# A change to a kernel

A Trainium2 kernel in Tile for eight cores. Each change is traced through the code before it is run; then its result is given, and at the end why.

## The inputs

From the reference program:

~~~python
kernel_name = 'mk_vit_tower_d1_tok_img2048_r4_af148f'
~~~

The reference program's inputs, by name, type and shape, before any split over the cores:

~~~text
x: bfloat16 [8, 256, 64, 2]
L0_tok_log_dt: bfloat16 [256]
L0_tok_log_w_real: bfloat16 [256, 64]
L0_tok_w_imag: bfloat16 [256, 64]
L0_attn_w_q: bfloat16 [512, 2048]
L0_attn_w_k: bfloat16 [512, 512]
L0_attn_w_v: bfloat16 [512, 512]
L0_attn_w_o: bfloat16 [2048, 512]
L0_ffn_select_weight: bfloat16 [8, 512, 8]
L0_ffn_select_mean_diff: bfloat16 [8, 512]
L0_ffn_imp_center: bfloat16 [8]
L0_ffn_imp_slope: bfloat16 [8]
L0_ffn_lora_update: bfloat16 [8, 512, 8]
L0_ffn_lora_degen: bfloat16 [8, 512, 8]
L0_ffn_bias_w: bfloat16 [8, 512]
L0_ffn_debias_w: bfloat16 [8, 512]
~~~

## The kernel

This version passes the check below.

~~~python
import numpy as np
import ml_dtypes
import concourse.bass as bass
import concourse.tile as tile
from concourse import mybir
from concourse.libnrt import PhysicalAddress, get_dma_mask_from_physical, logical_to_physical_core_id
BF = mybir.dt.bfloat16
F32 = mybir.dt.float32
ACT = mybir.ActivationFunctionType
ALU = mybir.AluOpType
AX = mybir.AxisListType
ET = mybir.EngineType
MAGIC = 12582912.0
TWO_PI = 6.283185
def input_shard_spec():
    ax = ("core_a", "core_b", "hbm")
    return {
        "x": (None, ax, None, None),
        "L0_tok_log_dt": (ax,),
        "L0_tok_log_w_real": (ax, None),
        "L0_tok_w_imag": (ax, None),
    }
def bc(ap, axis, n):
    ap = ap.unsqueeze(axis)
    shape = list(ap.shape)
    shape[axis] = n
    return ap.broadcast_to(shape)
def host_consts():
    p = np.arange(128)
    ident = np.eye(128, dtype=np.float32)
    mask = np.where(p[None, :] > p[:, None], np.float32(-1e30), np.float32(0.0))
    mask = np.concatenate([np.zeros((128, 128), np.float32), mask], axis=1)
    ones = np.ones((128, 128), np.float32)
    d = p % 64
    inv = 1.0 / 10000.0 ** (np.arange(0, 128, 2, dtype=np.float64) / 128)
    ang = np.arange(256)[None, :] * inv[d][:, None]
    cos, sin = np.cos(ang), np.sin(ang)
    sgn = np.where(p < 64, 1.0, -1.0)[:, None]
    sc = 1.0 / np.sqrt(128.0)
    sin_s = sin * sgn
    blob = np.concatenate([ident, ones, mask, cos * sc, sin_s * sc, cos, sin], axis=1)
    r = p % 2
    ph = np.zeros((128, 6), np.float64)
    ph[:, 0] = np.where(r == 0, 0.25, 0.0)
    ph[:, 1] = np.where(r == 0, 0.5, 0.25)
    ph[:, 2] = 0.25
    ph[:, 3] = 0.0
    ph[:, 4] = np.where(r == 0, 0.25, 0.5)
    ph[:, 5] = np.where(r == 0, 0.5, -0.25)
    lvec = np.concatenate([np.arange(16) * 8.0, np.arange(8), np.arange(4) * 128.0])
    f = np.zeros((128, 64), np.float64)
    f[:, 0:28] = lvec[None, :]
    f[:, 28:34] = ph
    f[:, 34:40] = ph * TWO_PI
    f[:, 40] = 1e-5
    f[:, 41] = np.float64(TWO_PI) * 0.25
    f[:, 42:50] = 2.0 ** (100 - 28 * np.arange(8))[None, :]
    perm = np.zeros((128, 128), np.float32)
    perm[p ^ 1, p] = np.where(r == 0, -1.0, 1.0)
    blob = np.concatenate([ident, perm, blob[:, 128:]], axis=1)
    return blob.astype(ml_dtypes.bfloat16), f.astype(np.float32)
def kernel(tc, ins, outs):
    nc = tc.nc
    out = outs[0]
    V, S, G, T, SY = nc.vector, nc.scalar, nc.gpsimd, nc.tensor, nc.sync
    x, log_dt, lwr, wim = ins["x"], ins["L0_tok_log_dt"], ins["L0_tok_log_w_real"], ins["L0_tok_w_imag"]
    wq, wk, wv, wo = (ins["L0_attn_w_" + c] for c in "qkvo")
    fsel, fmean, fcen, fslo, fupd, fdeg, fbias, fdeb = (
        ins["L0_ffn_" + n] for n in ("select_weight", "select_mean_diff", "imp_center", "imp_slope",
                                     "lora_update", "lora_degen", "bias_w", "debias_w"))
    cb_np, cf_np = host_consts()
    cb_d = nc.inline_tensor(cb_np)
    cf_d = nc.inline_tensor(cf_np)
    groups = [list(range(8))]
    with (
        tc.sbuf_pool(name="w", bufs=1) as wp,
        tc.sbuf_pool(name="wk", bufs=2) as kp,
        tc.sbuf_pool(name="xs", bufs=8) as xp_,
        tc.sbuf_pool(name="pk", bufs=3) as pk,
        tc.sbuf_pool(name="nsp", bufs=3) as nsp,
        tc.psum_pool(name="sc", bufs=4) as psc,
        tc.psum_pool(name="pt", bufs=1) as ppt,
        tc.psum_pool(name="po", bufs=1) as ppo,
        tc.psum_pool(name="acc", bufs=2) as pac,
    ):
        S.preload_act_table_set("natural_log_exp_and_others")
        ldt = wp.tile([32, 1], BF, name="ldt")
        wrw = wp.tile([32, 64], BF, name="wrw")
        wiw = wp.tile([32, 64], BF, name="wiw")
        xt = wp.tile([128, 2, 128], BF, name="xt")
        cf = wp.tile([128, 64], F32, name="cf")
        cb0 = wp.tile([128, 384], BF, name="cb0")
        cb = wp.tile([128, 1280], BF, name="cb")
        SY.dma_start(out=ldt[:], in_=log_dt[:].unsqueeze(1))
        SY.dma_start(out=wrw[:], in_=lwr[:, :])
        SY.dma_start(out=wiw[:], in_=wim[:, :])
        SY.dma_start(out=cf[:], in_=cf_d[:, :])
        SY.dma_start(out=xt[:], in_=x[:, :, :, :].flatten().rearrange("(t p f) -> p t f", t=2, p=128))
        SY.dma_start(out=cb0[:], in_=cb_d[:, 0:384])
        ident, perm, ones = (cb0[:, 128 * i:128 * i + 128] for i in range(3))
        maskb = cb[:, 0:256]
        cosk, sink, cosq, sinq = (cb[:, 256 + 256 * i:512 + 256 * i] for i in range(4))
        eps = cf[:, 40:41]
        wk_s = wp.tile([128, 4, 512], BF, name="wk_s")
        wv_s = wp.tile([128, 4, 512], BF, name="wv_s")
        wq_s = wp.tile([128, 4, 2048], BF, name="wq_s")
        wo_s = wp.tile([128, 16, 512], BF, name="wo_s")
        SY.dma_start(out=wk_s[:], in_=wk.rearrange("(b p) d -> p b d", p=128))
        SY.dma_start(out=cb[:], in_=cb_d[:, 384:1664])
        SY.dma_start(out=wv_s[:], in_=wv.rearrange("(b p) d -> p b d", p=128))
        for i in range(4):
            SY.dma_start(out=wq_s[:, i, :], in_=wq[128 * i:128 * i + 128, :])
        wf = wp.tile([128, 4, 144], BF, name="wf")
        dg = wp.tile([128, 4, 8, 9], BF, name="dg")
        md = wp.tile([24, 512], BF, name="md")
        rhs72 = wp.tile([72, 512], BF, name="rhs72")
        cs = wp.tile([1, 16], BF, name="cs")
        G.memset(wf[:, :, 72:144], 0.0)
        wfs = wf[:, :, 0:64].rearrange("p b (n s) -> p b n s", n=8)
        wfu = wf[:, :, 72:144].rearrange("p b (n s) -> p b n s", n=8)
        SY.dma_start(out=md[0:8, :], in_=fmean[:, :])
        SY.dma_start(out=md[8:16, :], in_=fdeb[:, :])
        SY.dma_start(out=md[16:24, :], in_=fbias[:, :])
        SY.dma_start(out=cs[:, 0:8], in_=fcen[:].unsqueeze(0))
        SY.dma_start(out=cs[:, 8:16], in_=fslo[:].unsqueeze(0))
        with nc.allow_non_contiguous_dma("ffn weights"):
            for b in range(4):
                sl = slice(128 * b, 128 * b + 128)
                SY.dma_start(out=wfs[:, b], in_=fsel[:, sl, :].rearrange("n p s -> p n s"))
                SY.dma_start(out=wfu[:, b, :, 0:8], in_=fupd[:, sl, :].rearrange("n p s -> p n s"))
        mt = wp.tile([128, 4, 24], BF, name="mt")
        pr = wp.tile([128, 4, 144], BF, name="pr")
        csb = wp.tile([128, 24], F32, name="csb")
        kc = wp.tile([128, 144], F32, name="kc")
        wm = wp.tile([128, 144], F32, name="wm")
        wc = wp.tile([128, 4, 144], BF, name="wc")
        order = tc.manual_schedule(engines={ET.PE, ET.DVE, ET.Activation, ET.Pool})
        order.__enter__()
        w1cm = tc.sbuf_pool(name="w1", bufs=1)
        w1 = w1cm.__enter__()
        identf = w1.tile([32, 32], F32, name="identf")
        G.memset(identf[:], 0.0)
        G.affine_select(out=identf[:], in_=identf[:], pattern=[[-1, 32]], compare_op=ALU.not_equal, fill=1.0,
                        base=0, channel_multiplier=1)
        dt_ = w1.tile([32, 1], F32, name="dt_")
        en = w1.tile([32, 64], F32, name="en")
        S.activation(out=dt_[:], in_=ldt[:], func=ACT.Exp)
        S.activation(out=en[:], in_=wrw[:], func=ACT.Exp)
        nat = w1.tile([32, 4, 64, 2], F32, name="nat")
        w2 = w1.tile([32, 64], F32, name="w2")
        w3 = w1.tile([32, 64], F32, name="w3")
        V.tensor_scalar(nat[:, 1], bc(en[:], 2, 2), dt_[:], -1.0, ALU.mult, ALU.mult)
        V.tensor_scalar(nat[:, 0], bc(wiw[:], 2, 2), dt_[:], 1.0 / (2.0 * np.pi), ALU.mult, ALU.mult)
        G.tensor_tensor(w2[:], en[:], en[:], ALU.mult)
        G.tensor_tensor(w3[:], wiw[:], wiw[:], ALU.mult)
        G.tensor_tensor(w2[:], w2[:], w3[:], ALU.add)
        tps = [(psc, "s")] * 4
        tq = w1.tile([128, 4, 32], F32, name="tq")
        def nat_t(i, eng):
            pool_, tag_ = tps[i]
            tp = pool_.tile([128, 32], F32, name=f"tp{i}", tag=tag_)
            T.transpose(tp[:], nat[:, i].rearrange("h n r -> h (n r)"), identf[:])
            if eng is S:
                S.copy(tq[:, i, :], tp[:])
            else:
                eng.tensor_copy(tq[:, i, :], tp[:])
        nat_t(1, V)
        nat_t(0, V)
        lvec = cf[:, 0:28]
        tt = w1.tile([128, 28, 32], F32, name="tt")
        ee = w1.tile([128, 28, 32], BF, name="ee")
        aa = w1.tile([128, 28, 32], F32, name="aa")
        er_t = w1.tile([128, 32], F32, name="er_t")
        er = er_t[:]
        kk = w1.tile([128, 2, 28, 32], F32, name="kk")
        dd = w1.tile([128, 2, 28, 32], F32, name="dd")
        ss = w1.tile([128, 2, 28, 32], BF, name="ss")
        tab = w1.tile([128, 2, 28, 32], BF, name="tab")
        rng = [(0, 16), (0, 16), (16, 24), (16, 24), (24, 28), (24, 28)]
        def scaled(dst, i, lo, hi, eng):
            eng.tensor_tensor(dst[:, lo:hi, :], bc(tq[:, i, :], 1, hi - lo), bc(lvec[:, lo:hi], 2, 32), ALU.mult)
        def trig(*gs):
            for g in gs:
                lo, hi = rng[g]
                V.tensor_scalar(kk[:, g % 2, lo:hi, :], tt[:, lo:hi, :], cf[:, 28 + g:29 + g], MAGIC, ALU.add, ALU.add)
            for g in gs:
                lo, hi = rng[g]
                V.scalar_tensor_tensor(dd[:, g % 2, lo:hi, :], kk[:, g % 2, lo:hi, :], MAGIC, tt[:, lo:hi, :],
                                       ALU.subtract, ALU.subtract)
        def sin(g):
            lo, hi = rng[g]
            return S.activation(out=ss[:, g % 2, lo:hi, :], in_=dd[:, g % 2, lo:hi, :], func=ACT.Sin,
                                scale=-TWO_PI, bias=cf[:, 34 + g:35 + g])
        scaled(tt, 0, 0, 16, V)
        scaled(aa, 1, 16, 28, G)
        scaled(aa, 1, 0, 16, V)
        scaled(tt, 0, 16, 28, G)
        S.activation(out=er, in_=tq[:, 1, :], func=ACT.Exp)
        S.activation(out=w3[:], in_=w2[:], func=ACT.Ln)
        S.activation(out=w2[:], in_=w3[:], func=ACT.Exp, scale=-1.0)
        S.activation(out=ee[:, 16:28, :], in_=aa[:, 16:28, :], func=ACT.Exp)
        S.activation(out=ee[:, 0:16, :], in_=aa[:, 0:16, :], func=ACT.Exp)
        G.tensor_tensor(nat[:, 2], bc(en[:], 2, 2), bc(w2[:], 2, 2), ALU.mult)
        G.tensor_tensor(nat[:, 3], bc(wiw[:], 2, 2), bc(w2[:], 2, 2), ALU.mult)
        trig(0)
        trig(2, 3)
        trig(4, 5)
        sin(0)
        sin(2)
        z1 = w1.tile([128, 6, 32], F32, name="z1")
        S.activation(out=z1[:, 0, :], in_=dd[:, 0, 17, :], func=ACT.Sin, scale=-TWO_PI, bias=cf[:, 36:37])
        sin(3)
        S.activation(out=z1[:, 1, :], in_=dd[:, 1, 17, :], func=ACT.Sin, scale=-TWO_PI)
        nat_t(2, S)
        nat_t(3, S)
        xps = [ppt.tile([128, 256], BF, name="xps0", tag="pt"), psc.tile([128, 256], BF, name="xps1", tag="s")]
        xdup = w1.tile([128, 2, 2, 64, 2], BF, name="xdup")
        xd = w1.tile([128, 2, 256], BF, name="xd")
        xv = xt[:].rearrange("p t (n r) -> p t n r", r=2)
        for comp in range(2):
            G.tensor_copy(xdup[:, comp], bc(xv[:, :, :, comp], 3, 2))
            for ti in range(2):
                T.transpose(xps[comp][:, 128 * ti:128 * ti + 128],
                            xdup[:, comp, ti].rearrange("p n r -> p (n r)"), ident)
        V.tensor_tensor(tab[:, 0, 0:16, :], ss[:, 0, 0:16, :], ee[:, 0:16, :], ALU.mult)
        xvp = ppo.tile([128, 16, 32], F32, name="xvp", tag="po")
        T.matmul(xvp[:], perm, tab[:, 0, 0:16, :], start=True, stop=True)
        V.tensor_tensor(tab[:, :, 16:24, :], ss[:, :, 16:24, :], bc(ee[:, 16:24, :], 1, 2), ALU.mult)
        sin(4)
        sin(5)
        S.copy(tab[:, 1, 0:16, :], xvp[:])
        for comp in range(2):
            S.copy(xd[:, comp, :], xps[comp][:])
        S.preload_act_table_set("natural_log_exp_and_others")
        NQ = 4
        HQ = 32 // NQ
        zab = [[w1.tile([128, 16, 8, HQ], BF, name=f"z{v}{hh}") for hh in range(NQ)] for v in range(2)]
        def zprod(v, hh):
            hs = slice(HQ * hh, HQ * hh + HQ)
            (G if (v, hh) in ((0, 3), (1, 3), (1, 2)) else V).tensor_tensor(zab[v][hh][:], bc(tab[:, v, 0:16, hs], 2, 8), bc(tab[:, v, 16:24, hs], 1, 16), ALU.mult)
        zprod(0, NQ - 1)
        zprod(1, NQ - 1)
        zprod(1, 2)
        V.tensor_tensor(z1[:, 3, :], z1[:, 0, :], er, ALU.mult)
        V.scalar_tensor_tensor(z1[:, 4, :], z1[:, 1, :], 2.0, er, ALU.mult, ALU.mult)
        V.tensor_scalar(z1[:, 3, :], z1[:, 3, :], -1.0, 2.0, ALU.add, ALU.mult)
        zprod(0, 0)
        fr = w1.tile([128, 4, 32], F32, name="fr")
        V.tensor_tensor(fr[:, 0:2, :], bc(z1[:, 3, :], 1, 2), tq[:, 2:4, :], ALU.mult)
        V.tensor_tensor(fr[:, 2:4, :], bc(z1[:, 4, :], 1, 2), tq[:, 2:4, :], ALU.mult)
        V.tensor_tensor(tab[:, :, 24:28, :], ss[:, :, 24:28, :], bc(ee[:, 24:28, :], 1, 2), ALU.mult)
        fq = w1.tile([128, 2, 32], BF, name="fq")
        V.tensor_tensor(fq[:, 0, :], fr[:, 3, :], fr[:, 0, :], ALU.subtract)
        V.scalar_tensor_tensor(fq[:, 1, :], fr[:, 2, :], -1.0, fr[:, 1, :], ALU.mult, ALU.subtract)
        zprod(1, 0)
        g1 = w1.tile([128, 2, 4, 32], BF, name="g1")
        g2 = w1.tile([128, 2, 4, 32], BF, name="g2")
        gg = w1.tile([128, 2, 4, 32], BF, name="gg")
        V.tensor_tensor(g1[:], tab[:, :, 24:28, :], bc(bc(fq[:, 0, :], 1, 4), 1, 2), ALU.mult)
        V.tensor_tensor(g2[:], tab[:, :, 24:28, :], bc(bc(fq[:, 1, :], 1, 4), 1, 2), ALU.mult)
        V.tensor_tensor(gg[:, 0], g1[:, 0], g2[:, 1], ALU.add)
        V.tensor_tensor(gg[:, 1], g1[:, 1], g2[:, 0], ALU.subtract)
        r1 = w1.tile([128, 8, 4, 32], BF, name="r1")
        r2 = w1.tile([128, 8, 4, 32], BF, name="r2")
        xdv = xd[:].rearrange("p k (c h) -> p k c h", c=8)
        send = wp.tile([128, 8, 4, 32], BF, name="send")
        wps = pac.tile([128, 384], F32, name="wps", tag="acc")
        def rprod(hs):
            V.tensor_tensor(r1[:, :, :, hs], bc(xdv[:, 0, :, hs], 2, 4), bc(gg[:, 0, :, hs], 1, 8), ALU.mult)
            V.tensor_tensor(r2[:, :, :, hs], bc(xdv[:, 1, :, hs], 2, 4), bc(gg[:, 1, :, hs], 1, 8), ALU.mult)
            V.tensor_tensor(r1[:, :, :, hs], r1[:, :, :, hs], r2[:, :, :, hs], ALU.add)
        rprod(slice(0, 16))
        zprod(0, 1)
        zprod(1, 1)
        rprod(slice(16, 32))
        zprod(0, 2)
        for hh in (0, 1, 3, 2):
            pool_, tag_ = tps[hh]
            ps = pool_.tile([128, HQ, 32], F32, name=f"s1_{hh}", tag=tag_)
            for h in range(HQ):
                rhs = r1[:, :, :, HQ * hh + h].rearrange("p c b -> p (c b)")
                for v in range(2):
                    T.matmul(ps[:, h, :], zab[v][hh][:, :, :, h].rearrange("p i j -> p (i j)"), rhs,
                             start=(v == 0), stop=(v == 1))
            if hh == 2:
                mps = ppt.tile([128, 4, 24], BF, name="mps", tag="pt")
                for b in range(4):
                    T.transpose(mps[:, b, :], md[:, 128 * b:128 * b + 128], ident[0:24, 0:24])
                V.tensor_scalar(mt[:], mps[:], -1.0, None, ALU.mult)
                for _ in range(5):
                    T.matmul(wps[:], ident, cb0[:], start=True, stop=True)
            S.copy(send[:, :, :, HQ * hh:HQ * hh + HQ], ps[:].rearrange("p h (c b) -> p c b h", c=8))
        order.__exit__(None, None, None)
        w1cm.__exit__(None, None, None)
        xr = wp.tile([128, 8, 128], BF, name="xr")
        with tc.collective(replica_groups=groups, shared_outs=[xr[:]], sems=1) as cc:
            (recv,) = cc.sems
            inc = cc.remote_dma_broadcast_einops(xr[:], send[:].rearrange("p c b h -> p c (b h)"),
                                                 remote_sem=recv, rearrange="R p S f -> S p R f")
            cc.wait_inc(recv, inc, acquire=[xr[:]])
        xrv = xr[:].rearrange("p r (b h) -> p r b h", b=4)
        xrb = xr[:].rearrange("p r (b h) -> p b r h", b=4)
        xm = wp.tile([128, 4, 256], BF, name="xm")
        sq = wp.tile([128, 4, 256], BF, name="sq")
        xc = wp.tile([128, 4, 256], BF, name="xc")
        s1 = psc.tile([128, 256], F32, name="ln_s1", tag="s")
        for b in range(4):
            T.matmul(s1[:], ones, xrv[:, :, b, :], start=(b == 0), stop=(b == 3))
        first = None
        for b in range(4):
            i_ = V.scalar_tensor_tensor(xm[:, b, :].rearrange("p (r h) -> p r h", r=8),
                                        s1[:].rearrange("p (r h) -> p r h", r=8), -1.0 / 512, xrb[:, b],
                                        ALU.mult, ALU.add)
            first = first or i_
            S.activation(out=sq[:, b, :], in_=xm[:, b, :], func=ACT.Square)
        G.tensor_copy(xc[:].rearrange("p b (r h) -> p b r h", r=8), xrb)
        def after_a2a(ins_):
            tc.add_manual_dep(ins_.ins, first.ins.name, mybir.DependencyInfo(
                mybir.DependencyClass.Sync, mybir.DependencyReason.DATA), reason="load behind the exchange")
        for i in range(4):
            after_a2a(SY.dma_start(out=wo_s[:, 4 * i:4 * i + 4, :],
                                   in_=wo[512 * i:512 * i + 512, :].rearrange("(b p) d -> p b d", p=128)))
            with nc.allow_non_contiguous_dma("ffn weights"):
                after_a2a(SY.dma_start(out=dg[:, i, :, 0:8],
                                       in_=fdeg[:, 128 * i:128 * i + 128, :].rearrange("n p s -> p n s")))
        prs = pr[:, :, 0:64].rearrange("p b (n s) -> p b n s", n=8)
        pru = pr[:, :, 72:144].rearrange("p b (n s) -> p b n s", n=8)
        G.tensor_scalar(wf[:, :, 64:72], mt[:, :, 0:8], 2.0, None, ALU.mult)
        for b in range(4):
            G.tensor_tensor(prs[:, b], wfs[:, b], bc(mt[:, b, 0:8], 2, 8), ALU.mult)
            G.tensor_tensor(pru[:, b], wfu[:, b], bc(mt[:, b, 8:16], 2, 9), ALU.mult)
        G.tensor_tensor(pr[:, :, 64:72], mt[:, :, 0:8], mt[:, :, 0:8], ALU.mult)
        lpcm = tc.sbuf_pool(name="late", bufs=1)
        lp = lpcm.__enter__()
        kT = lp.tile([128, 4, 256], BF, name="kT")
        kR = lp.tile([128, 4, 128], BF, name="kR")
        qA = [lp.tile([128, 2, 128], BF, name=f"qA{i}") for i in range(8)]
        qC = [lp.tile([128, 2, 128], BF, name=f"qC{i}") for i in range(8)]
        qB = [lp.tile([128, 2, 128], BF, name=f"qB{i}") for i in range(8)]
        v_s = [lp.tile([128, 512], BF, name=f"v{i}") for i in range(2)]
        def proj_mm(w, col0):
            ps = psc.tile([128, 2, 256], F32, name="pj", tag="s")
            for j in range(2):
                for b in range(4):
                    T.matmul(ps[:, j, :], w[:, b, col0 + 128 * j:col0 + 128 * j + 128], xm[:, b, :],
                             start=(b == 0), stop=(b == 3))
            xs = xp_.tile([128, 2, 256], BF, name="rp_x")
            S.copy(xs[:], ps[:])
            return xs
        order = tc.manual_schedule(engines={ET.PE, ET.DVE, ET.Activation, ET.Pool})
        order.__enter__()
        wps = psc.tile([128, 384], F32, name="wps2", tag="s")
        for _ in range(2):
            T.matmul(wps[:], ident, cb0[:], start=True, stop=True)
        kps0 = psc.tile([128, 2, 256], F32, name="pj", tag="s")
        s2 = psc.tile([128, 256], F32, name="ln_s2", tag="s")
        s2t = ppo.tile([128, 18], F32, name="ln_s2t", tag="po")
        T.matmul(s2t[:, 2:18], ones[0:1, :], cs[:], start=True, stop=True)
        for b in range(4):
            T.matmul(kps0[:, 0, :], wk_s[:, b, 0:128], xm[:, b, :], start=(b == 0), stop=(b == 3))
        for b in range(4):
            T.matmul(s2[:], ones, sq[:, b, :], start=(b == 0), stop=(b == 3))
        for b in range(4):
            T.matmul(kps0[:, 1, :], wk_s[:, b, 128:256], xm[:, b, :], start=(b == 0), stop=(b == 3))
        for i in range(2):
            for b in range(4):
                T.matmul(s2t[:, i:i + 1], sq[:, b, 128 * i:128 * i + 128], ones[:, 0:1], start=(b == 0), stop=(b == 3))
        rs = wp.tile([128, 256], BF, name="rs")
        lnv1 = wp.tile([128, 258], F32, name="lnv1")
        rt = wp.tile([128, 2], F32, name="rt")
        S.activation(out=lnv1[:, 0:256], in_=s2[:], func=ACT.Ln, bias=eps, scale=1.0 / 512)
        S.activation(out=rs[:], in_=lnv1[:, 0:256], func=ACT.Exp, scale=-0.5)
        tbl = wp.tile([128, 4, 256], BF, name="tbl")
        V.tensor_tensor(tbl[:, 0:2], cb[:, 256:768].rearrange("p (k t) -> p k t", k=2), bc(rs[:], 1, 2), ALU.mult)
        xk = [xp_.tile([128, 2, 256], BF, name="rp_x")]
        S.copy(xk[0][:], kps0[:])
        S.activation(out=lnv1[:, 256:258], in_=s2t[:, 0:2], func=ACT.Ln, bias=eps, scale=1.0 / 512)
        S.activation(out=rt[:], in_=lnv1[:, 256:258], func=ACT.Exp, scale=-0.5)
        S.copy(csb[:, 0:16], s2t[:, 2:18])
        G.tensor_tensor(csb[:, 16:24], csb[:, 0:8], csb[:, 8:16], ALU.mult)
        G.tensor_scalar(csb[:, 8:16], csb[:, 8:16], -1.0, None, ALU.mult)
        xq = {}
        def q_mm(g, i):
            ps = psc.tile([128, 2, 256], F32, name="pj", tag="s")
            for j in range(2):
                c0 = 512 * g + 256 * i + 128 * j
                for b in range(4):
                    T.matmul(ps[:, j, :], wq_s[:, b, c0:c0 + 128], xm[:, b, :], start=(b == 0), stop=(b == 3))
            return ps
        def q_evac(g, i, ps):
            xs = xp_.tile([128, 2, 256], BF, name="rp_x")
            S.copy(xs[:], ps[:])
            xq.setdefault(g, []).append(xs)
        def q_half(g, i):
            q_evac(g, i, q_mm(g, i))
        def q_rope(g, i):
            V.tensor_tensor(qA[2 * g + i][:], xq[g][i][:, :, 0:128], bc(tbl[:, 2, 0:128], 1, 2), ALU.mult)
            V.tensor_tensor(qB[2 * g + i][:], xq[g][i][:, :, 0:128], bc(tbl[:, 3, 0:128], 1, 2), ALU.mult)
        tb3 = wp.tile([128, 128], BF, name="tb3")
        def sign_table():
            S.copy(tb3[0:64], tbl[0:64, 3, 128:256])
            S.activation(out=tb3[64:128], in_=tbl[64:128, 3, 128:256], func=ACT.Copy, scale=-1.0)
        tbq = [lp.tile([128, 2, 128], BF, name=f"tbq{i}") for i in range(8)]
        def q1_tb(g, i):
            xs, tb = xq[g][i], tbq[2 * g + i]
            G.tensor_tensor(tb[0:64], xs[64:128, :, 128:256], bc(tb3[64:128], 1, 2), ALU.mult)
            G.tensor_tensor(tb[64:128], xs[0:64, :, 128:256], bc(tb3[0:64], 1, 2), ALU.mult)
        def q1_mul(g, i, eng):
            eng.tensor_tensor(qC[2 * g + i][:], xq[g][i][:, :, 128:256], bc(tbl[:, 2, 128:256], 1, 2), ALU.mult)
        def q1_add(g, i, eng):
            eng.tensor_tensor(qC[2 * g + i][:], qC[2 * g + i][:], tbq[2 * g + i][:], ALU.add)
        def k_rope(g0, n, eng):
            xs, ks = xk[g0 // 2][:, g0 % 2:g0 % 2 + n], slice(g0, g0 + n)
            ta = kp.tile([128, n, 256], BF, name=f"rp_a{n}")
            tb = kp.tile([128, n, 256], BF, name=f"rp_b{n}")
            eng.tensor_tensor(tb[0:64], xs[64:128], bc(tbl[64:128, 1], 1, n), ALU.mult)
            eng.tensor_tensor(tb[64:128], xs[0:64], bc(tbl[0:64, 1], 1, n), ALU.mult)
            eng.tensor_tensor(ta[:], xs, bc(tbl[:, 0], 1, n), ALU.mult)
            V.tensor_tensor(kT[:, ks, :], ta[:], tb[:], ALU.add)
            V.tensor_copy(kR[0:64, ks, :], kT[64:128, ks, 0:128])
            V.tensor_scalar(kR[64:128, ks, :], kT[0:64, ks, 0:128], -1.0, None, ALU.mult)
        def v_proj():
            for i in range(2):
                ps = psc.tile([128, 512], F32, name="pv", tag="s")
                for b in range(4):
                    T.matmul(ps[:], xm[:, b, 128 * i:128 * i + 128], wv_s[:, b, :], start=(b == 0), stop=(b == 3))
                S.activation(out=v_s[i][:], in_=ps[:], func=ACT.Copy, scale=rt[:, i:i + 1])
        oT = lp.tile([128, 16, 256], BF, name="oT")
        fin = []
        class Ffn:
            def __init__(self, t_, h2):
                self.t, self.h2 = t_, h2
                self.ln = kp.tile([128, 8], F32, name="ln")
                self.mv = kp.tile([128, 2], F32, name="mv")
                self.sm = kp.tile([128, 8, 8], F32, name="sm")
                self.gm = kp.tile([128, 6], F32, name="gm")
                self.fs = kp.tile([128, 144], F32, name="fs")
                self.rstd = self.ln[:, 1:2]
            def hb_copy(self):
                self.hb = kp.tile([128, 512], BF, name="hb")
                (S.copy if self.t else V.tensor_copy)(self.hb[:], self.h2[:])
            def stats(self):
                self.st = kp.tile([128, 6], F32, name="st")
                V.bn_stats(self.st[:], self.h2[:])
            def xpose(self):
                self.xp = [psc.tile([128, 256], BF, name="xp0", tag="s"), psc.tile([128, 256], BF, name="xp1", tag="s")]
                for b in range(4):
                    T.transpose(self.xp[b // 2][:, 128 * (b % 2):128 * (b % 2) + 128],
                                self.hb[:, 128 * b:128 * b + 128], ident)
            def ht_copy(self):
                self.hT = kp.tile([128, 512], BF, name="hT")
                S.copy(self.hT[:, 0:256], self.xp[0][:])
                V.tensor_copy(self.hT[:, 256:512], self.xp[1][:])
            def aggr(self):
                V.bn_aggr(self.mv[:], self.st[:])
                S.activation(out=self.ln[:, 0:1], in_=self.mv[:, 1:2], func=ACT.Ln, bias=eps)
                S.activation(out=self.rstd, in_=self.ln[:, 0:1], func=ACT.Exp, scale=-0.5)
            def proj(self):
                self.fp = psc.tile([128, 144], F32, name="fp", tag="s")
                for b in range(4):
                    T.matmul(self.fp[:], self.hT[:, 128 * b:128 * b + 128], wc[:, b, :], start=(b == 0), stop=(b == 3))
            def norms(self):
                ln, rstd = self.ln, self.rstd
                V.scalar_tensor_tensor(ln[:, 2:3], self.mv[:, 1:2], 512.0, rstd, ALU.mult, ALU.mult)
                G.tensor_scalar(ln[:, 4:5], rstd, 1.0, None, ALU.add)
                G.tensor_scalar(ln[:, 5:6], rstd, -1.0, None, ALU.mult)
                G.tensor_tensor(ln[:, 6:7], self.mv[:, 0:1], rstd, ALU.mult)
                G.tensor_tensor(ln[:, 3:4], self.mv[:, 0:1], ln[:, 5:6], ALU.mult)
            def fs_a(self):
                V.scalar_tensor_tensor(self.fs[:, 0:72], self.fp[:, 0:72], self.rstd, kc[:, 0:72], ALU.mult, ALU.add)
                V.tensor_tensor(self.ln[:, 2:3], self.ln[:, 2:3], self.rstd, ALU.mult)
            def gate1(self):
                sm = self.sm
                self.a2 = kp.tile([128, 8, 8], F32, name="a2")
                fsv = self.fs[:, 0:64].rearrange("p (n s) -> p n s", n=8)
                V.tensor_tensor(self.a2[:], fsv, fsv, ALU.mult)
                V.tensor_scalar(sm[:, 1, :], self.fs[:, 64:72], self.ln[:, 2:3], None, ALU.add)
                V.reciprocal(sm[:, 1, :], sm[:, 1, :])
                V.tensor_reduce(sm[:, 0, :], self.a2[:], AX.X, ALU.add)
                V.tensor_tensor(sm[:, 1, :], sm[:, 1, :], csb[:, 8:16], ALU.mult)
            def gate2(self):
                sm = self.sm
                V.tensor_tensor(sm[:, 0, :], sm[:, 0, :], sm[:, 1, :], ALU.mult)
                V.tensor_tensor(sm[:, 0, :], sm[:, 0, :], csb[:, 16:24], ALU.add)
                S.activation(out=sm[:, 2, :], in_=sm[:, 0, :], func=ACT.Exp)
            def fs_b(self):
                V.scalar_tensor_tensor(self.fs[:, 72:144], self.fp[:, 72:144], self.rstd, kc[:, 72:144],
                                       ALU.mult, ALU.add)
            def pick(self):
                sm, gm = self.sm, self.gm
                V.tensor_scalar(sm[:, 2, :], sm[:, 2, :], 1.0, 1e38, ALU.add, ALU.min, accum_out=gm[:, 0:1])
                V.scalar_tensor_tensor(sm[:, 3, :], sm[:, 2, :], gm[:, 0:1], cf[:, 42:50], ALU.is_le, ALU.mult,
                                       accum_out=gm[:, 1:2])
                V.reciprocal(gm[:, 2:3], gm[:, 0:1])
            def masked(self):
                self.mk = kp.tile([128, 8, 9], BF, name="mk")
                V.scalar_tensor_tensor(self.mk[:], bc(self.sm[:, 3, :], 2, 9), self.gm[:, 1:2],
                                       self.fs[:, 72:144].rearrange("p (n s) -> p n s", n=8), ALU.is_ge, ALU.mult)
            def coefs(self):
                gm, ln = self.gm, self.ln
                V.tensor_scalar(gm[:, 4:5], gm[:, 2:3], ln[:, 5:6], ln[:, 4:5], ALU.mult, ALU.add)
                V.tensor_scalar(gm[:, 5:6], gm[:, 2:3], ln[:, 6:7], ln[:, 3:4], ALU.mult, ALU.add)
            def skip(self):
                gm = self.gm
                self.hx = kp.tile([128, 512], F32, name="hx")
                for c in range(self.t + 1):
                    w_ = slice(256 * c, 256 * c + 512 // (self.t + 1))
                    S.activation(out=self.hx[:, w_], in_=self.h2[:, w_], func=ACT.Identity, scale=gm[:, 4:5],
                                 bias=gm[:, 5:6])
            def mk_t(self):
                self.mkp = psc.tile([72, 128], BF, name="mkp", tag="s")
                T.transpose(self.mkp[:], self.mk[:].rearrange("p n s -> p (n s)"), ident)
            def expert(self):
                mkT = kp.tile([72, 128], BF, name="mkT")
                V.tensor_copy(mkT[:], self.mkp[:])
                self.yp = []
                for c in range(self.t + 1):
                    w_ = slice(256 * c, 256 * c + 512 // (self.t + 1))
                    yp = psc.tile([128, 512 // (self.t + 1)], F32, name="yp", tag="s")
                    T.matmul(yp[:], mkT[:], rhs72[:, w_], start=True, stop=True)
                    self.yp.append(yp)
            def final(self):
                fo = kp.tile([128, 512], BF, name="fo")
                fin.append(fo)
                for c in range(self.t + 1):
                    w_ = slice(256 * c, 256 * c + 512 // (self.t + 1))
                    V.scalar_tensor_tensor(fo[:, w_], self.yp[c][:], self.gm[:, 2:3], self.hx[:, w_], ALU.mult, ALU.add)
        allf = [lp.tile([128, 8, 512], BF, name=f"allf{t_}") for t_ in range(2)]
        cccm = tc.collective(replica_groups=groups, shared_outs=[allf[0][:], allf[1][:]], sems=3)
        def gather(t_, cc):
            tok = slice(128 * t_, 128 * t_ + 128)
            for arm in tc.SwitchCoreId([ET.Pool, ET.SP], n=128):
                rank = arm.logical % 8
                root = arm.logical - rank
                phys = logical_to_physical_core_id(root, arm.node_id_4)
                pa = PhysicalAddress.from_phys(phys, node_id=arm.node_id_4)
                masks = {}
                for r in range(1, 8):
                    src = logical_to_physical_core_id(root + r, arm.node_id_4)
                    masks[r] = get_dma_mask_from_physical(src, phys)
                pieces = [(0, 256, cc.sems[1]), (256, 512, cc.sems[2])] if t_ else [(0, 512, cc.sems[0])]
                if rank:
                    for lo, hi, sem in pieces:
                        cc.remote_dma(allf[t_][:, rank, lo:hi], fin[t_][:, lo:hi], remote_sem=sem,
                                      pid=pa.pnc, routing_id=pa.rid, dma_engine_mask=masks[rank])
                else:
                    if t_ == 0:
                        cc.wait_entry_barrier(synchronizes=[allf[0][:], allf[1][:]])
                    tot = sum(bin(m).count("1") for m in masks.values())
                    SY.dma_start(out=out[0, tok, :], in_=fin[t_][:])
                    for lo, hi, sem in pieces:
                        cc.wait_inc(sem, tot, acquire=[allf[t_][:, 1:8, lo:hi]])
                        SY.dma_start(out=out[1:8, tok, lo:hi].rearrange("c p l -> p c l"),
                                     in_=allf[t_][:, 1:8, lo:hi])
        items = [(t_, g) for t_ in range(2) for g in range(4)]
        prob, trans, acc = {}, {}, {}
        sc = {}
        def sc_mm(i):
            t_, g = items[i]
            nk, hps = 128 * (t_ + 1), 4 // (t_ + 1)
            nm = kp.tile([128, 4], F32, name="nm")
            rsum = kp.tile([128, 4], F32, name="rsum")
            pe = pk.tile([128, 4, nk], BF, name=f"pe{t_}")
            banks = []
            for jj in range(4 // hps):
                sA = psc.tile([128, hps, nk], F32, name="sA", tag="s")
                for j2 in range(hps):
                    j = jj * hps + j2
                    T.matmul(sA[:, j2, :], (qC if t_ else qA)[2 * g + j // 2][:, j % 2, :], kT[:, g, 0:nk],
                             start=True, stop=(t_ == 1))
                    if t_ == 0:
                        T.matmul(sA[:, j2, :], qB[2 * g + j // 2][:, j % 2, :], kR[:, g, 0:nk], start=False, stop=True)
                banks.append([sA, None])
            sc[i] = nm, banks
            prob[i] = pe, rsum
        def te(i, *js):
            t_, g = items[i]
            nk, hps = 128 * (t_ + 1), 4 // (t_ + 1)
            nm, banks = sc[i]
            pe, rsum = prob[i]
            for j in js:
                bank, j2 = banks[j // hps], j % hps
                if bank[1] is None:
                    bank[1] = nsp.tile([128, hps, nk], F32, name="ns", tag="ns")
                sA, ns = bank
                V.tensor_tensor_reduce(ns[:, j2, :], sA[:, j2, :], maskb[:, 256 - nk:256], -1.0, 3.0e38,
                                       ALU.add, ALU.min, nm[:, j:j + 1])
                S.activation(out=pe[:, j, :], in_=ns[:, j2, :], func=ACT.Exp, scale=-1.0,
                             bias=nm[:, j:j + 1], accum_out=rsum[:, j:j + 1])
        def normalise(i):
            pe, rsum = prob[i]
            rinv = kp.tile([128, 4], F32, name="rinv")
            V.reciprocal(rinv[:], rsum[:])
            for j in range(4):
                V.tensor_scalar(pe[:, j, :], pe[:, j, :], rinv[:, j:j + 1], None, ALU.mult)
        def transposes(i):
            t_, g = items[i]
            pe, _ = prob[i]
            pts = pk.tile([128, 4, t_ + 1, 128], BF, name=f"pts{t_}")
            if i < 6:
                SY.dma_start_transpose(out=pts[:].rearrange("p j b q -> p (j b) q"),
                                       in_=pe[:].rearrange("p j k -> p (j k)"))
            else:
                pp = [ppt.tile([128, 4, 128], BF, name="pp0", tag="pt"),
                      psc.tile([128, 4, 128], BF, name="pp1", tag="s")]
                for half in range(2):
                    for jj in range(4):
                        j, blk = 2 * half + jj // 2, jj % 2
                        T.transpose(pp[half][:, jj, :], pe[:, j, 128 * blk:128 * blk + 128], ident)
                pps[i] = pp
            trans[i] = pts
        pps = {}
        def t_evac(i):
            V.tensor_copy(trans[i][:, 0:2].rearrange("p j b q -> p (j b) q"), pps[i][0][:])
            S.copy(trans[i][:, 2:4].rearrange("p j b q -> p (j b) q"), pps[i][1][:])
        def pv(i):
            t_, g = items[i]
            vs, ts = slice(128 * g, 128 * g + 128), slice(128 * t_, 128 * t_ + 128)
            if i == 7:
                for hf in range(2):
                    o0 = (psc if hf else ppo).tile([128, 2, 128], F32, name=f"oh{hf}", tag="s" if hf else "po")
                    for blk in range(2):
                        T.matmul(o0[:], v_s[blk][:, vs], trans[i][:, 2 * hf:2 * hf + 2, blk], start=(blk == 0), stop=(blk == 1))
                    (S.copy if hf else V.tensor_copy)(oT[:, 4 * g + 2 * hf:4 * g + 2 * hf + 2, ts], o0[:])
                return
            o0 = ppo.tile([128, 4, 128], F32, name="o0", tag="po")
            for blk in range(t_ + 1):
                T.matmul(o0[:], v_s[blk][:, vs], trans[i][:, :, blk], start=(blk == 0), stop=(blk == t_))
            S.copy(oT[:, 4 * g:4 * g + 4, ts], o0[:])
        def out_proj(i):
            t_, g = items[i]
            ts = slice(128 * t_, 128 * t_ + 128)
            if g == 0:
                acc[t_] = pac.tile([128, 512], F32, name="h2", tag="acc")
            h2 = acc[t_]
            for h in range(4 * g, 4 * g + 4):
                T.matmul(h2[:], oT[:, h, ts], wo_s[:, h, :], start=(h == 0), stop=(h == 15), skip_group_check=True)
            if g == 0:
                for b in range(4):
                    T.matmul(h2[:, 128 * b:128 * b + 128], xc[:, b, ts], ident,
                             start=False, stop=False, skip_group_check=True)
        q_half(0, 0)
        q_half(0, 1)
        k_rope(0, 1, V)
        V.tensor_tensor(tbl[:, 2:4], cb[:, 768:1280].rearrange("p (k t) -> p k t", k=2), bc(rs[:], 1, 2), ALU.mult)
        q_rope(0, 0)
        q_rope(0, 1)
        sign_table()
        q_half(1, 0)
        q_half(1, 1)
        for i in range(2):
            q1_tb(0, i)
            q1_mul(0, i, G)
            q1_add(0, i, G)
        sc_mm(0)
        k_rope(1, 1, V)
        pk1 = [psc.tile([128, 2, 256], F32, name="pj", tag="s")]
        for j in range(2):
            for b in range(4):
                T.matmul(pk1[0][:, j, :], wk_s[:, b, 256 + 128 * j:384 + 128 * j], xm[:, b, :],
                         start=(b == 0), stop=(b == 3))
        te(0, 0, 1)
        xk.append(xp_.tile([128, 2, 256], BF, name="rp_x"))
        S.copy(xk[1][:], pk1[0][:])
        te(0, 2, 3)
        q_rope(1, 0)
        q_rope(1, 1)
        q_half(2, 0)
        sc_mm(1)
        k_rope(2, 1, V)
        p21 = q_mm(2, 1)
        te(1, 0, 1)
        q_evac(2, 1, p21)
        normalise(0)
        transposes(0)
        te(1, 2, 3)
        q_rope(2, 0)
        q_rope(2, 1)
        for i in range(2):
            q1_tb(1, i)
            q1_mul(1, i, G)
        p30 = q_mm(3, 0)
        kps = ppt.tile([128, 2, 144], F32, name="kps", tag="pt")
        for k_, w_ in enumerate((pr, wf)):
            for b in range(4):
                T.matmul(kps[:, k_], ones, w_[:, b, :], start=(b == 0), stop=(b == 3))
        sc_mm(2)
        q_evac(3, 0, p30)
        k_rope(3, 1, V)
        p31 = q_mm(3, 1)
        te(2, 0, 1)
        q_evac(3, 1, p31)
        normalise(1)
        transposes(1)
        te(2, 2, 3)
        G.tensor_scalar(dg[:, :, :, 8], mt[:, :, 16:24], -1.0, None, ALU.mult)
        for i in range(2):
            q1_tb(2, i)
            q1_mul(2, i, G)
        q_rope(3, 0)
        q_rope(3, 1)
        v_proj()
        sc_mm(3)
        for i in range(2):
            q1_add(1, i, V)
        te(3, 0, 1)
        pv(0)
        sc_mm(4)
        normalise(2)
        transposes(2)
        te(3, 2, 3)
        for i in range(2):
            q1_tb(3, i)
        for i in range(3, 7):
            te(i + 1, 0, 1, 2)
            pv(i - 2)
            out_proj(i - 3)
            normalise(i)
            transposes(i)
            te(i + 1, 3)
            if i == 3:
                for k_ in range(2):
                    q1_add(2, k_, V)
                    q1_mul(3, k_, V)
            if i == 4:
                for k_ in range(2):
                    q1_add(3, k_, V)
            if i + 2 < 8:
                sc_mm(i + 2)
            if i == 5:
                V.tensor_copy(kc[:], kps[:, 0])
                V.tensor_scalar(wm[:], kps[:, 1], 1.0 / 512, None, ALU.mult)
                G.tensor_tensor(wc[:], wf[:], bc(wm[:], 1, 4), ALU.subtract)
                G.memset(kc[:, 72:144].rearrange("p (n s) -> p n s", n=8)[:, :, 8], 1.0)
        f0 = Ffn(0, acc[0])
        t_evac(6)
        f0.hb_copy()
        pv(5)
        out_proj(4)
        normalise(7)
        transposes(7)
        f0.xpose()
        t_evac(7)
        f0.stats()
        pv(6)
        f0.ht_copy()
        f0.aggr()
        out_proj(5)
        dps = ppt.tile([72, 512], BF, name="dps", tag="pt")
        for b in range(4):
            T.transpose(dps[:, 128 * b:128 * b + 128], dg[:, b].rearrange("p n s -> p (n s)"), ident)
        f0.proj()
        f0.norms()
        pv(7)
        f0.fs_a()
        f0.gate1()
        f0.gate2()
        f0.fs_b()
        V.tensor_copy(rhs72[:], dps[:])
        out_proj(6)
        f0.pick()
        f0.masked()
        f0.mk_t()
        f0.coefs()
        f0.skip()
        out_proj(7)
        f0.expert()
        f1 = Ffn(1, acc[1])
        f0.final()
        f1.hb_copy()
        f1.stats()
        f1.xpose()
        f1.ht_copy()
        f1.aggr()
        f1.proj()
        f1.norms()
        f1.fs_a()
        f1.gate1()
        f1.gate2()
        f1.fs_b()
        f1.pick()
        f1.masked()
        f1.mk_t()
        f1.coefs()
        f1.skip()
        f1.expert()
        f1.final()
        order.__exit__(None, None, None)
        cc = cccm.__enter__()
        gather(0, cc)
        gather(1, cc)
        cccm.__exit__(None, None, None)
        lpcm.__exit__(None, None, None)
~~~

## The check

Each version is built for the chip and then run in the instruction-level simulator with its race detector on. The run must end, and the outputs must be finite and agree with the reference within bounds. A version can fail by a data race, a semaphore race, a deadlock, NaN or inf, wrong values, a read of memory that it has not written, or a refusal by the build. The simulator fills memory that was never written with NaN and refuses most reads of bytes that still belong to an earlier tile. Tile gives a tile its slot at its first write; tiles of one tag take their slots in the order in which the code first writes them, while other ready work may be reordered; a deadlock over slots is found when the kernel is built.

## Change 1, to the kernel above

~~~diff
--- before.py
+++ after.py
@@ -630,12 +630,13 @@
         def out_proj(i):
             t_, g = items[i]
             ts = slice(128 * t_, 128 * t_ + 128)
-            if g == 0:
-                acc[t_] = pac.tile([128, 512], F32, name="h2", tag="acc")
+            if i == 0:
+                acc[0] = pac.tile([128, 512], F32, name="h2", tag="acc")
             h2 = acc[t_]
             for h in range(4 * g, 4 * g + 4):
-                T.matmul(h2[:], oT[:, h, ts], wo_s[:, h, :], start=(h == 0), stop=(h == 15), skip_group_check=True)
-            if g == 0:
+                T.matmul(h2[:], oT[:, h, ts], wo_s[:, h, :], start=(i == 0 and h == 0), stop=(h == 15),
+                         skip_group_check=True)
+            if i == 0:
                 for b in range(4):
                     T.matmul(h2[:, 128 * b:128 * b + 128], xc[:, b, ts], ident,
                              start=False, stop=False, skip_group_check=True)
@@ -697,6 +698,7 @@
         for i in range(2):
             q1_tb(2, i)
             q1_mul(2, i, G)
+            q1_add(2, i, G)
         q_rope(3, 0)
         q_rope(3, 1)
         v_proj()
@@ -711,27 +713,28 @@
         te(3, 2, 3)
         for i in range(2):
             q1_tb(3, i)
+            q1_mul(3, i, G)
+            q1_add(3, i, G)
         for i in range(3, 7):
             te(i + 1, 0, 1, 2)
+            if i == 4:
+                V.tensor_copy(kc[:], kps[:, 0])
+                V.tensor_scalar(wm[:], kps[:, 1], 1.0 / 512, None, ALU.mult)
+                G.tensor_tensor(wc[:], wf[:], bc(wm[:], 1, 4), ALU.subtract)
+                G.memset(kc[:, 72:144].rearrange("p (n s) -> p n s", n=8)[:, :, 8], 1.0)
             pv(i - 2)
             out_proj(i - 3)
             normalise(i)
             transposes(i)
             te(i + 1, 3)
-            if i == 3:
-                for k_ in range(2):
-                    q1_add(2, k_, V)
-                    q1_mul(3, k_, V)
-            if i == 4:
-                for k_ in range(2):
-                    q1_add(3, k_, V)
             if i + 2 < 8:
                 sc_mm(i + 2)
-            if i == 5:
-                V.tensor_copy(kc[:], kps[:, 0])
-                V.tensor_scalar(wm[:], kps[:, 1], 1.0 / 512, None, ALU.mult)
-                G.tensor_tensor(wc[:], wf[:], bc(wm[:], 1, 4), ALU.subtract)
-                G.memset(kc[:, 72:144].rearrange("p (n s) -> p n s", n=8)[:, :, 8], 1.0)
+            if i == 4:
+                acc[1] = pac.tile([128, 512], F32, name="h2", tag="acc")
+                T.matmul(acc[1][:], maskb[:, 0:128], cb[:, 0:512], start=True, stop=False, skip_group_check=True)
+                for b in range(4):
+                    T.matmul(acc[1][:, 128 * b:128 * b + 128], xc[:, b, 128:256], ident,
+                             start=False, stop=False, skip_group_check=True)
         f0 = Ffn(0, acc[0])
         t_evac(6)
         f0.hb_copy()
@@ -739,35 +742,35 @@
         out_proj(4)
         normalise(7)
         transposes(7)
+        t_evac(7)
+        pv(6)
         f0.xpose()
-        t_evac(7)
         f0.stats()
-        pv(6)
         f0.ht_copy()
         f0.aggr()
-        out_proj(5)
         dps = ppt.tile([72, 512], BF, name="dps", tag="pt")
         for b in range(4):
             T.transpose(dps[:, 128 * b:128 * b + 128], dg[:, b].rearrange("p n s -> p (n s)"), ident)
+        pv(7)
+        V.tensor_copy(rhs72[:], dps[:])
         f0.proj()
         f0.norms()
-        pv(7)
+        out_proj(5)
         f0.fs_a()
         f0.gate1()
         f0.gate2()
         f0.fs_b()
-        V.tensor_copy(rhs72[:], dps[:])
         out_proj(6)
         f0.pick()
         f0.masked()
-        f0.mk_t()
         f0.coefs()
         f0.skip()
         out_proj(7)
+        f0.mk_t()
         f0.expert()
         f1 = Ffn(1, acc[1])
+        f1.hb_copy()
         f0.final()
-        f1.hb_copy()
         f1.stats()
         f1.xpose()
         f1.ht_copy()
~~~

### Trace

1. The diff, hunk by hunk.
 - `out_proj`: `acc[0]` is made only at `i == 0`. The start flag becomes `i == 0 and h == 0`, and the residual through `xc` is added only at `i == 0`. It touches PSUM tag "acc".
 - `q1_add(2, i, G)` joins the Pool work on `qC[4..5]`, `tbq[4..5]`.
 - `q1_mul(3, i, G)` and `q1_add(3, i, G)` come before the loop; the Vector versions for groups 2 and 3 are removed from it.
 - The `kc`/`wm`/`wc` block moves from the end of trip 5 to early in trip 4 (reads `kps`, tag "pt").
 - At the end of trip 4, `acc[1]` is made, cleared by a matmul of `maskb[:, 0:128]` with `cb[:, 0:512]`, then given its `xc` residual.
 - Tail: `t_evac(7)`, `pv(6)` move before `f0.xpose`; `pv(7)`, the `rhs72` copy, `out_proj(5)`, `f0.mk_t`, `f1.hb_copy` change places.

2. `acc[1]` first. Is the stationary operand zero? `blob` ends as ident 0:128, perm 128:256, ones 256:384, mask 384:640. `cb` holds columns 384:1664, so `cb[:, 0:256]` is the mask. Its first 128 columns are `np.zeros((128, 128))`, and `lhsT` is exact zero. The moving operand is 512 columns: 256 of mask and 256 of `cos * sc`. The mask holds -1e30, which is finite in bf16, so each product is plus or minus 0 and no NaN arises. The output is [128, 512] F32, 2048 bytes, one bank, legal for a matmul.

3. Accumulation bits. The clearing matmul has `start=True` and covers all 512 columns on all 128 partitions, so it overwrites with 0 and leaves the bits set. The four identity matmuls have `start=False` and add `xc[:, b, 128:256]` on columns 128b to 128b+127. Then `out_proj(4)` has i=4, g=0, h=0: start is False, so it adds. `out_proj(7)` has h=15 with `stop=True`. The Trainium skill's PSUM page states that a matmul without `first_mm` adds where the bit is set. No other `start=True` falls in that bank, so the sum is residual plus 16 heads, as before.

4. `acc[0]`: at i=0, h=0 start is True, h=1..3 add, then four residual matmuls add. i=1..3 have start False and `acc[t_]` is `acc[0]`. Does any t=1 call come before `acc[1]` exists? Loop calls are `out_proj(i - 3)` for i=3..6, that is 0..3. `out_proj(4)` comes after the loop and `acc[1]` is made in trip 4. No.

5. Slots of "acc", two: `wps` takes one, `acc[0]` the second in trip 3, `acc[1]` the first in trip 4. The last access of the early `wps` is the five warm-up matmuls in the first section; later warm-up matmuls use `wps2` in tag "s". It is free, so no wait cycle.

6. Pool additions, group 2: `q1_add(2, i, G)` reads `qC[4+i]` written by `q1_mul(2, i, G)` and `tbq[4+i]` written by `q1_tb(2, i)`, both just ahead. Consecutive Pool instructions are not a barrier between its cores (the skill's GPSIMD page), but Tile tracks the tile dependency and emits the wait. Both operands and the output are in SBUF, so Pool may touch them.

7. Group 3: `xq[3]` is filled by `q_evac(3, 0, p30)` and `q_evac(3, 1, p31)`, ahead of the new lines. `tbl` and `tb3` are written before. Consumers: `sc_mm(6)` in trip 4 reads `qC[4..5]`, `sc_mm(7)` in trip 5 reads `qC[6..7]`. Was every removed add replaced exactly once? Groups 0, 2, 3 on G, group 1 on V by `q1_add(1, i, V)`. Yes. The "rp_x" tag has 8 slots for 10 tiles, and the tenth is written before the new Pool lines, so no slot waits on them.

8. `kc` block in trip 4: `kps` was written by matmuls before `sc_mm(2)`. DVE reads it, Pool makes `wc` from `wf` and `wm`, and its memset follows the DVE copy through the tracked `kc` tile. The Pool queue reaches these after group 3, which needs earlier ACT copies and `tbl`, written before by DVE. The first reader of `wc` is `f0.proj`. "pt" has one slot: `kps` is released by the `wm` op, and the next "pt" tile is `pp0` in trip 6. It closes with more slack than before.

9. Tail, tag "pt": `pp0` of 6 is read by `t_evac(6)`; `pp0` of 7 is written in `transposes(7)`, read by `t_evac(7)`; `dps` follows. The DVE order is `t_evac(6)`, `hb_copy`, `normalise(7)`, `t_evac(7)`, so each read precedes the next write without a loop.

10. Tag "s", four slots: trip 6 holds two `sA` banks of item 7 and `pp1`. After `te(7,3)` both `sA` are free. Then come `pp1` of 7, `xp0`, `xp1`, and `oh1` in `pv(7)`: at most four. `fp` is a fifth tile, but `pp1` was evacuated by ACT in `t_evac(7)`, ahead of every ACT instruction that could depend on `fp`. `mkp` and `yp` follow; `xp0`/`xp1` of f1 need slots, and `fp` is released by `fs_b` and `mkp` by the `mkT` copy, both ahead.

11. Tag "po", one slot: `pv(6)` is copied by ACT before `ht_copy`; `oh0` in `pv(7)` waits for that copy. PE's `pv(6)` needs `trans[6]` from `t_evac(6)`. `pv(7)` needs `trans[7]`, and `t_evac(7)` is printed before it. "pts1" has 3 slots for 4 tiles: the fourth waits for `pv(4)`, which runs in trip 6.

12. Queue cycles in the tail. PE: `out_proj(4)`, `transposes(7)`, `pv(6)`, `xpose`, `dps`, `pv(7)`, `proj`, `out_proj(5)`, `out_proj(6)`, `out_proj(7)`, `mk_t`. DVE: `t_evac(7)`, stats, `ht_copy`, `bn_aggr`, `oh0` copy, `rhs72` copy, `fs_a` onward. ACT: `t_evac(7)`, `pv(6)` copy, `ht_copy`, Ln/Exp, `oh1` copy, gate Exp, skip. Every wait points to an instruction printed earlier, so no cycle forms. `out_proj(5)` reads `oT` from `pv(5)`, `out_proj(6)` from `pv(6)`, `out_proj(7)` from `pv(7)`, all written ahead.

13. `f1.hb_copy` before `f0.final`: for t=1 it is `S.copy` of `acc[1]` after `out_proj(7)`. `f0.final` still appends to `fin` first, and `rhs72` is written before `f0.expert`. "hb" has two slots for two tiles. `mk_t` still follows `masked`, and `coefs` and `skip` do not use `mkp`. `gather` is untouched.

14. Bank conflicts: `acc[0]` read by DVE and ACT and `acc[1]` written by PE are live together, so they lie in different banks; same-tile pairs are ordered by Tile. No SBUF tile was added.

15. No fault survives. The riskiest new access is `out_proj(4)` with no start flag, and `T.matmul(acc[1][:], maskb[:, 0:128], cb[:, 0:512], start=True, ...)` closes it with exact zeros over the whole bank. The forecast is a pass.

Verdict before the run: it passes the check (chance of passing: 91 in 100).

### Result

The version passed the check.

## Why change 1 passed

A near version deadlocked:

~~~text
concourse.bass_interp.DeadlockException: Deadlock detected!
Tile pp0_978 (needed by I-980, InstMatmult from kernel.py::609) is waiting for a slot of tag 'pt' of pool 'pt' (bufs=1); all of that tag's slots are held by kps_707.
If the tiles on a line above must be live at the same time, raise bufs= for their tag or give some of them another tag.
Core 0, ins I-981, InstMatmult from kernel.py::609 deadlocked waiting for instruction I-980, InstMatmult from kernel.py::609 to start in instruction I-981
Core 0, ins I-982, InstMatmult from kernel.py::609 deadlocked waiting for instruction I-981, InstMatmult from kernel.py::609 to start in instruction I-982
[cut]
~~~

From that version to this one:

~~~diff
--- before.py
+++ after.py
@@ -718,4 +718,9 @@
         for i in range(3, 7):
             te(i + 1, 0, 1, 2)
+            if i == 4:
+                V.tensor_copy(kc[:], kps[:, 0])
+                V.tensor_scalar(wm[:], kps[:, 1], 1.0 / 512, None, ALU.mult)
+                G.tensor_tensor(wc[:], wf[:], bc(wm[:], 1, 4), ALU.subtract)
+                G.memset(kc[:, 72:144].rearrange("p (n s) -> p n s", n=8)[:, :, 8], 1.0)
             pv(i - 2)
             out_proj(i - 3)
@@ -737,8 +742,4 @@
         out_proj(4)
         normalise(7)
-        V.tensor_copy(kc[:], kps[:, 0])
-        V.tensor_scalar(wm[:], kps[:, 1], 1.0 / 512, None, ALU.mult)
-        G.tensor_tensor(wc[:], wf[:], bc(wm[:], 1, 4), ALU.subtract)
-        G.memset(kc[:, 72:144].rearrange("p (n s) -> p n s", n=8)[:, :, 8], 1.0)
         transposes(7)
         t_evac(7)
~~~

The easiest place to break is the single slot of tag "pt" (`ppt`, `bufs=1`). `kps` holds it from its matmuls until `V.tensor_scalar(wm[:], kps[:, 1], ...)`, its last reader. The next tile of the tag is `pp0`, written by `transposes(6)` in trip 6. This version reads `kps` in trip 4, under `if i == 4:`, so DVE frees the slot two trips before PE needs it.

The near version put the same four lines after `normalise(7)`. DVE runs in the written order there, and `t_evac(6)`, which reads `pp0`, stands ahead of them. `pp0` waits for the slot, the slot waits for the `kps` reads, and those wait on DVE behind `t_evac(6)`, which waits for `pp0`. The message says it: `pp0_978` needs tag 'pt', held by `kps_707`; the DVE half of the cycle is read from the code, since the lines shown name only matmuls.

The deciding rule comes from the code and the message: a slot's last reader must precede, on its ordered engine, anything needing the slot's next tile.

The other risk, `start` removed from `out_proj(4)`, is held by the clearing matmul: zero `maskb[:, 0:128]`, full bank, `start=True`.

On a chip. No chip run of this version is shown, and a pass in the simulator leaves that open.

The trace in hindsight. The forecast was right. Step 8 decided it: `kps` is released by the `wm` op and the next "pt" tile is `pp0` in trip 6. Step 9 carries the tag on to `dps`. 

The pass settles, for the simulator, the doubts about the seeded `acc[1]` bank, the group 2 and 3 work moved to Pool, and the tail order. Step 12's claim that every wait points backwards rested on abridged queue lists (the DVE list leaves out the op in `f0.norms()`), but the recount agrees. The trace named no second fault.

To carry over. When the last reads of a tile in a one-slot tag are moved under a manual schedule, check that they stand, on their engine, before every instruction that needs the tag's next tile.
